# Own plans for the last four iterations of the chunk pipeline, with the idle first-FFN half of `hs` lent to late second-FFN chunks

A Trainium2 kernel in raw Bass, reviewed for correctness before it was run.

## The reference

~~~python
import numpy as np
import jax
import jax.numpy as jnp
def _softmax(x, axis=-1):
    return jax.nn.softmax(x, axis=axis)
def _gelu(x):
    return jax.nn.gelu(x, approximate=True)
def _silu(x):
    return jax.nn.silu(x)
def _sigmoid(x):
    return jax.nn.sigmoid(x)
def _layernorm(x, axis=-1, eps=1e-05):
    m = jnp.mean(x, axis=axis, keepdims=True)
    v = jnp.var(x, axis=axis, keepdims=True)
    return (x - m) / jnp.sqrt(v + eps)
def _scatter_add(tgt, idx, src, axis=0):
    return tgt.at[idx].add(src)
def _segment_sum(src, seg, n):
    return jax.ops.segment_sum(src, seg, n)
kernel_name = 'mk_macaron_d1_jaxref_r8_e6e42c'
def setup_inputs(seed: int=0):
    np.random.seed(seed)
    _w = jnp.asarray
    def _L0_attn_setup():
        import jax, jax.numpy as jnp
        import numpy as np
        H = 128
        D_IN = 256
        N = 16
        K = 4
        R = 128
        EPS = 1e-06
        def _rmsnorm(x, w):
            var = jnp.mean(jnp.square(x), axis=-1, keepdims=True)
            return x * jax.lax.rsqrt(var + EPS) * w
        def _selective_scan(x, dt, Bm, Cm, A_log, D_param):
            A = -jnp.exp(A_log)
            def step(h, inp):
                dt_t, B_t, C_t, x_t = inp
                dA = jnp.exp(dt_t[..., None] * A[None])
                h = dA * h + (dt_t * x_t)[..., None] * B_t[:, None, :]
                y = jnp.einsum('bdn,bn->bd', h, C_t)
                return (h, y)
            B_, L_, d = x.shape
            h0 = jnp.zeros((B_, d, A.shape[1]), jnp.float32)
            xs = (dt.swapaxes(0, 1), Bm.swapaxes(0, 1), Cm.swapaxes(0, 1), x.swapaxes(0, 1))
            _, ys = jax.lax.scan(step, h0, xs)
            return ys.swapaxes(0, 1) + D_param * x
        key = jax.random.key(seed)
        ks = jax.random.split(key, 12)
        B, L = (2, 256)
        s = lambda *sh: 1.0 / np.sqrt(sh[-1])
        inp = {'x': jax.random.normal(ks[0], (B, L, H), jnp.float32), 'norm_w': jnp.ones((H,), jnp.float32), 'in_proj_w': jax.random.normal(ks[1], (2 * D_IN, H), jnp.float32) * s(H), 'conv_w': jax.random.normal(ks[2], (D_IN, 1, K), jnp.float32) * s(K), 'conv_b': jnp.zeros((D_IN,), jnp.float32), 'x_proj_w': jax.random.normal(ks[3], (R + 2 * N, D_IN), jnp.float32) * s(D_IN), 'dt_proj_w': jax.random.normal(ks[4], (D_IN, R), jnp.float32) * D_IN ** (-0.5), 'dt_proj_b': jax.random.uniform(ks[5], (D_IN,), jnp.float32, 0.001, 0.1), 'A_log': jnp.log(jnp.broadcast_to(jnp.arange(1, N + 1, dtype=jnp.float32), (D_IN, N))), 'D_param': jnp.ones((D_IN,), jnp.float32), 'out_proj_w': jax.random.normal(ks[6], (H, D_IN), jnp.float32) * s(D_IN)}
        return inp
    _L0_attn_in = _L0_attn_setup()
    def _L0_ffn_setup():
        import jax, jax.numpy as jnp
        import numpy as np
        H = 128
        I = 128
        E = 8
        key = jax.random.key(seed)
        ks = jax.random.split(key, 8)
        s = 0.02
        x = jax.random.normal(ks[0], (4, 256, H), dtype=jnp.float32)
        Wg = jax.random.normal(ks[1], (H, E), dtype=jnp.float32) * s
        bg = jnp.zeros((E,), dtype=jnp.float32)
        W1 = jax.random.normal(ks[2], (E, H, I), dtype=jnp.float32) * s
        b1 = jnp.zeros((E, I), dtype=jnp.float32)
        W2 = jax.random.normal(ks[3], (E, I, H), dtype=jnp.float32) * s
        b2 = jnp.zeros((E, H), dtype=jnp.float32)
        return {'x': x, 'Wg': Wg, 'bg': bg, 'W1': W1, 'b1': b1, 'W2': W2, 'b2': b2}
    _L0_ffn_in = _L0_ffn_setup()
    _d = {'L0_attn_x': _L0_attn_in['x'], 'L0_attn_norm_w': _L0_attn_in['norm_w'], 'L0_attn_in_proj_w': _L0_attn_in['in_proj_w'], 'L0_attn_conv_w': _L0_attn_in['conv_w'], 'L0_attn_conv_b': _L0_attn_in['conv_b'], 'L0_attn_x_proj_w': _L0_attn_in['x_proj_w'], 'L0_attn_dt_proj_w': _L0_attn_in['dt_proj_w'], 'L0_attn_dt_proj_b': _L0_attn_in['dt_proj_b'], 'L0_attn_A_log': _L0_attn_in['A_log'], 'L0_attn_D_param': _L0_attn_in['D_param'], 'L0_attn_out_proj_w': _L0_attn_in['out_proj_w'], 'L0_ffn_Wg': _L0_ffn_in['Wg'], 'L0_ffn_bg': _L0_ffn_in['bg'], 'L0_ffn_W1': _L0_ffn_in['W1'], 'L0_ffn_b1': _L0_ffn_in['b1'], 'L0_ffn_W2': _L0_ffn_in['W2'], 'L0_ffn_b2': _L0_ffn_in['b2']}
    _x0 = _d['L0_attn_x']
    _d['L0_attn_x'] = jax.random.normal(jax.random.fold_in(jax.random.key(seed), 1), (32, 256, 128), dtype=_x0.dtype)
    del _x0
    return _d
def reference(L0_attn_x, L0_attn_norm_w, L0_attn_in_proj_w, L0_attn_conv_w, L0_attn_conv_b, L0_attn_x_proj_w, L0_attn_dt_proj_w, L0_attn_dt_proj_b, L0_attn_A_log, L0_attn_D_param, L0_attn_out_proj_w, L0_ffn_Wg, L0_ffn_bg, L0_ffn_W1, L0_ffn_b1, L0_ffn_W2, L0_ffn_b2):
    def _L0_attn_ref(x, norm_w, in_proj_w, conv_w, conv_b, x_proj_w, dt_proj_w, dt_proj_b, A_log, D_param, out_proj_w):
        import jax, jax.numpy as jnp
        import numpy as np
        H = 128
        D_IN = 256
        N = 16
        K = 4
        R = 128
        EPS = 1e-06
        def _rmsnorm(x, w):
            var = jnp.mean(jnp.square(x), axis=-1, keepdims=True)
            return x * jax.lax.rsqrt(var + EPS) * w
        def _selective_scan(x, dt, Bm, Cm, A_log, D_param):
            A = -jnp.exp(A_log)
            def step(h, inp):
                dt_t, B_t, C_t, x_t = inp
                dA = jnp.exp(dt_t[..., None] * A[None])
                h = dA * h + (dt_t * x_t)[..., None] * B_t[:, None, :]
                y = jnp.einsum('bdn,bn->bd', h, C_t)
                return (h, y)
            B_, L_, d = x.shape
            h0 = jnp.zeros((B_, d, A.shape[1]), jnp.float32)
            xs = (dt.swapaxes(0, 1), Bm.swapaxes(0, 1), Cm.swapaxes(0, 1), x.swapaxes(0, 1))
            _, ys = jax.lax.scan(step, h0, xs)
            return ys.swapaxes(0, 1) + D_param * x
        residual = x
        xn = _rmsnorm(x, norm_w)
        xz = xn @ in_proj_w.T
        x_path, z_path = jnp.split(xz, 2, axis=-1)
        xc = x_path.swapaxes(1, 2)
        xc = jax.lax.conv_general_dilated(xc, conv_w, window_strides=(1,), padding=[(K - 1, 0)], feature_group_count=D_IN, dimension_numbers=('NCH', 'OIH', 'NCH'))
        xc = xc + conv_b[None, :, None]
        x_path = jax.nn.silu(xc.swapaxes(1, 2))
        x_dbl = x_path @ x_proj_w.T
        dt_x, Bm, Cm = (x_dbl[..., :R], x_dbl[..., R:R + N], x_dbl[..., R + N:])
        dt = jax.nn.softplus(dt_x @ dt_proj_w.T + dt_proj_b)
        y = _selective_scan(x_path.astype(jnp.float32), dt.astype(jnp.float32), Bm.astype(jnp.float32), Cm.astype(jnp.float32), A_log.astype(jnp.float32), D_param.astype(jnp.float32))
        y = y.astype(x.dtype) * jax.nn.silu(z_path)
        return y @ out_proj_w.T + residual
    def _L0_ffn_ref(x, Wg, bg, W1, b1, W2, b2):
        import jax, jax.numpy as jnp
        import numpy as np
        H = 128
        I = 128
        E = 8
        B, S, Hd = x.shape
        xf = x.reshape(-1, Hd)
        logits = xf @ Wg + bg
        gates = jax.nn.softmax(logits, axis=-1)
        idx = jnp.argmax(gates, axis=-1)
        h = jax.nn.gelu(jnp.einsum('th,ehi->tei', xf, W1) + b1, approximate=False)
        y = jnp.einsum('tei,eih->teh', h, W2) + b2
        out = jnp.take_along_axis(y, idx[:, None, None], axis=1)[:, 0, :]
        return out.reshape(B, S, Hd)
    x = L0_attn_x
    x = x + 0.5 * _L0_ffn_ref(_layernorm(x, axis=-1), L0_ffn_Wg, L0_ffn_bg, L0_ffn_W1, L0_ffn_b1, L0_ffn_W2, L0_ffn_b2)
    x = x + _L0_attn_ref(_layernorm(x, axis=-1), L0_attn_norm_w, L0_attn_in_proj_w, L0_attn_conv_w, L0_attn_conv_b, L0_attn_x_proj_w, L0_attn_dt_proj_w, L0_attn_dt_proj_b, L0_attn_A_log, L0_attn_D_param, L0_attn_out_proj_w)
    x = x + 0.5 * _L0_ffn_ref(_layernorm(x, axis=-1), L0_ffn_Wg, L0_ffn_bg, L0_ffn_W1, L0_ffn_b1, L0_ffn_W2, L0_ffn_b2)
    return x
_drawn_inputs = setup_inputs
def setup_inputs(seed=0):
    import zlib
    import numpy as np
    out = dict(_drawn_inputs(seed))
    spreads = {'L0_attn_norm_w': (1.0, 0.2),
     'L0_attn_conv_b': (0.0, 0.1),
     'L0_attn_D_param': (1.0, 0.2),
     'L0_ffn_bg': (0.0, 0.1),
     'L0_ffn_b1': (0.0, 0.8),
     'L0_ffn_b2': (0.0, 0.1)}
    factors = {'L0_attn_dt_proj_b': 8.0, 'L0_ffn_W1': 2.864}
    for name, (base, spread) in spreads.items():
        noise = np.random.default_rng([zlib.crc32(name.encode()), seed]).standard_normal(out[name].shape)
        drawn = base * np.exp(spread * noise) if base else spread * noise
        out[name] = jnp.asarray(drawn.astype(out[name].dtype))
    for name, factor in factors.items():
        out[name] = (out[name] * factor).astype(out[name].dtype)
    return out
~~~

## The kernel before

This version passed the check below.

Parts that the change does not touch are left out, as marked.

~~~python
from contextlib import ExitStack
import concourse.bass as bass
import numpy as np
from concourse import mybir
F32 = mybir.dt.float32
BF16 = mybir.dt.bfloat16
ALU = mybir.AluOpType
ACT = mybir.ActivationFunctionType
AX_X = mybir.AxisListType.X
P = 128
H = 128
L = 256
NTOK = 32 * L
CH = 2 * L
NB = CH // L
J = CH // P
NCH = NTOK // CH
DI = 256
HF = DI // P
N = 16
K = 4
R = 128
E = 8
BIG = 1.0e30
LN_EPS, RMS_EPS = 1e-5, 1e-6
NQ, GG, D32 = 4, 4, 32
SLOTS = 16
UN = 2 * SLOTS
FAR, A_TOP = 1.0e36, -1.0e-30
XR = 8
HR = 8
NA = 3
LEAD_X = 1
LEAD_P = 3
EXP_LN = "natural_log_exp_and_others"
FIRST, LAST = -4, NCH
LN_OFF = {0: 3, 1: -1}
BANK = {"ln_f1": 0, "z0": 0, "bc": 0, "dt0": 0, "gate_f2": 0, "ln_p": 0, "x0": 0,
        "gate_f1": 1, "z1": 1, "dt1": 1, "oh_f1": 1, "ln_f2": 1, "oh_f2": 1, "x1": 1, "out": None}
OFF = {"ln_f1": 3, "gate_f1": 3, "oh_f1": 3, "ln_p": 2, "x1": 2, "x0": 2, "z0": 1, "z1": 1, "bc": 1, "dt1": 1, "dt0": 1,
       "out": -1, "ln_f2": -1, "gate_f2": -1, "oh_f2": -1}
class Plan:
    def __init__(self, stages=(), w1=(), direct=(), w2=(), act=None, dve=None, pool=None, sp=None):
        self.pe_at = {name: (slot, k) for name, slot, k in stages}
        self.g_seq = [name for name, *_ in sorted(stages, key=lambda use: use[1:])]
        self.w1_order = sorted((s, k, w, e, off) for w, e, s, k, _, _, off in w1)
        self.w1_takes = sorted((s, k, w, e, off) for w, e, _, _, s, k, off in w1)
        self.direct, self.w2 = direct, w2
        self.act, self.dve, self.pool, self.sp = act or {}, dve or {}, pool or {}, sp or {}
    def w1_units(self, s, k):
        return [(w, e, off) for at, j, w, e, off in self.w1_order if (at, j) == (s, k)]
    def w1_copies(self, s, k):
        return [(w, e, off) for at, j, w, e, off in self.w1_takes if (at, j) == (s, k)]
    def direct_units(self, s, k):
        return [(w, e, off) for w, e, at, j, _, off in self.direct if (at, j) == (s, k)]
    def direct_gelus(self, s):
        return [(w, e, off) for w, e, _, _, at, off in self.direct if at == s]
    def w2_units(self, s, k):
        return [(w, e, off) for w, e, at, j, off in self.w2 if (at, j) == (s, k)]
def experts(*places):
    return list(zip(range(E), places))
STEADY = Plan(
    stages=[("ln_f1", 0, 0), ("gate_f1", 0, 2), ("z0", 1, 0), ("z1", 1, 2), ("out", 2, 2), ("bc", 4, 1), ("dt1", 5, 0),
            ("dt0", 5, 1), ("oh_f1", 5, 1), ("ln_f2", 9, 0), ("gate_f2", 10, 1), ("oh_f2", 12, 0), ("ln_p", 13, 0),
            ("x1", 14, 0), ("x0", 14, 1)],
    w1=[*[(0, e, *at, 3) for e, at in experts((8, 0, 8, 0), (9, 0, 9, 0), (10, 0, 10, 0), (10, 2, 10, 3), (10, 3, 10, 3),
                                              (11, 1, 11, 0), (12, 0, 12, 0), (12, 2, 13, 0))],
        *[(1, e, *at) for e, at in experts((14, 1, 14, 0, -1), (15, 0, 15, 0, -1), (15, 1, 15, 1, -1), (15, 3, 15, 3, -1),
                                           (1, 0, 0, 2, -2), (2, 0, 2, 1, -2), (3, 0, 3, 0, -2), (4, 1, 4, 1, -2))]],
    w2=[*[(0, e, s, 1, 2) for e, s in experts(5, 6, 7, 7, 8, 8, 9, 9)],
        *[(1, e, *at) for e, at in experts((13, 0, -2), (14, 1, -2), (15, 1, -2), (15, 2, -2), (0, 1, -3), (0, 1, -3),
                                           (1, 1, -3), (2, 1, -3))]],
    act={"silu": 3.0, "bc": 4.0, "dt1": 5.0, "dt0": 5.5, "soft": 6.0, "gelu_f2": [(10.5, -2)], "ln_f2": 9.5, "ln_p": 13.0,
         "taps": 14.0, "gelu_f1": 15.5},
    dve={"gate_f1": 1.25, "gated1": 1.25, "y_f2": [(3.5, -3)], "out": 3.25, "stats_f2": 4.0, "oh_f1": 7.0, "gated0": 9.5,
         "y_f1": 10.0, "stats_p": 10.5, "gate_f2": 11.0, "stats_f1": 12.0, "oh_f2": 12.0, "tap01": 15.0, "tap2": 15.5},
    pool={"root_f2": 5.5, "norm_f2": 6.0, "dt": 7.0, "dtx": 7.5, "root_p": 11.0, "norm_p": 11.0, "res_p": 12.5,
          "root_f1": 12.5, "norm_f1": 13.0},
    sp={"x_out": [(5, -3)], "x_in": 5, "bc": 5, "b0": 8, "dt": 8, "b1": 10, "c0": 10, "b2": 12, "c1": 12, "b3": 14,
        "dtx1": 14, "c2": 14, "dt1": 15, "c3": 15})
FILL = {
    -4: Plan(dve={"stats_f1": 0}, pool={"root_f1": 0, "norm_f1": 1}),
    -3: Plan(
        stages=[("ln_f1", 0, 0), ("gate_f1", 0, 1), ("oh_f1", 1, 0)],
        direct=[(0, e, 2 + e, 1, 2 + e, 3) for e in range(E)],
        w2=[(0, e, 4 + e, 2, 3) for e in range(E)],
        act={"ln_f1": 0}, dve={"gate_f1": 0, "oh_f1": 1, "stats_f1": 2}, pool={"root_f1": 0, "norm_f1": 1},
        sp={"x_in": 0}),
    -2: Plan(
        stages=[("ln_f1", 0, 0), ("gate_f1", 0, 1), ("oh_f1", 1, 0), ("ln_p", 6, 0), ("x1", 7, 0), ("x0", 7, 1)],
        direct=[(0, e, *at, 3) for e, at in experts((2, 1, 2), (3, 1, 3), (4, 1, 4), (5, 1, 5), (6, 1, 7), (8, 1, 8),
                                                    (9, 1, 9), (10, 1, 10))],
        act={"ln_f1": 0, "ln_p": 6, "taps": 7.5},
        dve={"gate_f1": 0, "y_f1": 1, "stats_p": 1.5, "oh_f1": 2, "stats_f1": 3, "tap01": 8, "tap2": 8.5},
        pool={"root_p": 1, "norm_p": 1.5, "res_p": 1.5, "root_f1": 5, "norm_f1": 6}, sp={"x_in": 0}),
    -1: Plan(
        stages=[("z1", 0, 0), ("z0", 0, 1), ("bc", 2, 0), ("dt1", 3, 0), ("dt0", 3, 1), ("ln_f1", 4, 0), ("gate_f1", 5, 0),
                ("oh_f1", 6, 0), ("ln_p", 10, 0), ("x1", 11, 0), ("x0", 11, 1)],
        w1=[(0, e, 7 + e, 1, 7 + e, 0, 3) for e in range(E)],
        w2=[(0, e, s, 1, 2) for e, s in experts(1, 1, 4, 4, 4, 5, 5, 5)],
        act={"silu": 0, "bc": 2, "dt1": 3, "dt0": 3, "soft": 3.5, "ln_f1": 4.5, "ln_p": 10.5, "taps": 11.5, "gelu_f1": 15.5},
        dve={"gate_f1": 5, "y_f1": 6, "stats_p": 6.5, "oh_f1": 7, "stats_f1": 8, "tap01": 12, "tap2": 12.5},
        pool={"dt": 4, "dtx": 4.5, "root_p": 6.5, "norm_p": 7, "res_p": 7, "root_f1": 9, "norm_f1": 10},
        sp={"x_in": 0, "bc": 2, "b0": 3, "b1": 3, "c0": 3, "b2": 4, "c1": 4, "b3": 5, "c2": 5, "c3": 5, "dt": 6, "dtx1": 7,
            "dt1": 7}),
}
FINAL = Plan(
    stages=[("out", 2, 2), ("ln_f2", 6, 0), ("gate_f2", 7, 0), ("oh_f2", 8, 0)],
    w1=[*[(1, 4 + k, *at, -2) for k, at in enumerate([(1, 0, 0, 2), (2, 0, 2, 0), (2, 1, 2, 2), (3, 0, 3, 0)])],
        *[(1, e, *at, -1) for e, at in experts((9, 0, 9, 1), (9, 2, 10, 1), (10, 2, 11, 1), (11, 2, 12, 1), (12, 2, 13, 1),
                                               (13, 2, 14, 0), (14, 1, 14, 2), (15, 1, 15, 0))]],
    w2=[*[(1, e, s, 1, -3) for e, s in zip(range(4, E), (0, 0, 1, 2))],
        *[(1, e, s, 1, -2) for e, s in experts(5, 6, 6, 7, 7, 8, 8, 9)]],
    act={"gelu_f2": [(3.5, -2), (15.5, -1)], "ln_f2": 6.0},
    dve={"gated1": 1.5, "out": 3.25, "y_f2": [(3.5, -3), (10.5, -2)], "stats_f2": 4.0, "gate_f2": 8.0, "oh_f2": 9.0,
         "gated0": 9.5},
    pool={"root_f2": 5.0, "norm_f2": 5.5}, sp={"x_out": [(5, -3), (12, -2)]})
DRAIN = Plan(
    stages=[("out", 1, 0), ("ln_f2", 4, 0), ("gate_f2", 5, 0), ("oh_f2", 6, 0)],
    direct=[(1, e, 7 + e, 1, 7 + e, -1) for e in range(E)],
    w2=[(1, 0, 0, 1, -2), (1, 1, 0, 1, -2), *[(1, e, 1, 1, -2) for e in range(2, E)],
        *[(1, e, 9 + e, 2, -1) for e in range(6)], (1, 6, 15, 1, -1), (1, 7, 15, 1, -1)],
    act={"ln_f2": 4.5},
    dve={"gated1": 0.5, "out": 1.5, "stats_f2": 2, "y_f2": [(3, -2), (15.5, -1)], "gate_f2": 5, "oh_f2": 6.5},
    pool={"root_f2": 2, "norm_f2": 2.5}, sp={"x_out": [(4, -2), (15, -1)]})
def plan_of(i):
    return {**FILL, NCH - 1: FINAL, NCH: DRAIN}.get(i, STEADY)
DIRECT = [(0, 0), (0, 1), (1, NCH - 1)]
RB = 1 + NA
IN_PY = [(0, 4), (0, 6)]
EARLY = {(15, 0): 2, (5, 1): 14}
EARLY_B = {2: (6, 7)}
D_AT = {(8, 1): 0, (10, 3): 1}
POOL_C = (1, 2, 5, 9, 14)
NP = len(POOL_C)
NV = UN - 2 * NP
def has(i, off):
    return 0 <= i + off < NCH
def g_uses(i, name):
    n = sum(BANK[use] == BANK[name] and has(k, OFF[use]) for k in range(FIRST, i) for use in plan_of(k).g_seq)
    seq = plan_of(i).g_seq
    return n + sum(BANK[use] == BANK[name] and has(i, OFF[use]) for use in seq[:seq.index(name)])
def in_py(plan, w, e):
    return plan is STEADY and (w, e) in IN_PY
def w1_uses(i, w, e, off):
    def count(k, order):
        return sum(has(k, off) and not in_py(plan_of(k), v, u) for *_, v, u, off in order)
    order = plan_of(i).w1_order
    at = [unit[2:] for unit in order].index((w, e, off))
    return sum(count(k, plan_of(k).w1_order) for k in range(FIRST, i)) + count(i, order[:at])
def direct_no(w, chunk, e):
    return E * DIRECT.index((w, chunk)) + e
def on_pool(s):
    return sum(m in POOL_C for m in range(s))
def on_dve(u):
    return sum(m // 2 not in POOL_C for m in range(u))
def place(s):
    return s // 8, s % 8 // 2, s % 2
class Iteration:
    def __init__(self, i0):
        self.i0 = i0
        self.plan = plan_of(i0)
    def has(self, off):
        return has(self.i0, off)
    def wait(self, eng, sem, off, each, k):
        n = each * (self.i0 + off) + k
        if n > 0:
            eng.wait_ge(sem, n)
    def wait_full(self, eng, g_full, name):
        eng.wait_ge(g_full[BANK[name]], g_uses(self.i0, name) + 1)
    def wait_read(self, eng, g_free, name):
        eng.wait_ge(g_free[BANK[name]], g_uses(self.i0, name) + 1)
    def wait_free(self, eng, g_free, name):
        n = g_uses(self.i0, name)
        if n > 0:
# ... lines 176 to 190 left out
def macaron_kernel(nc, x, winT, wx, wxT, wdtT, woT, norm_w, conv_w, conv_b, dt_b, a_log, d_param,
                   wg, bg, w1, b1, w2, b2, ident, rank, diag, block, bc_dram, out):
    dt_dram = nc.dram_tensor("dt_rows", (2, D32, HF, GG, CH), F32, kind="Internal").ap()
    dtx_dram = nc.dram_tensor("dtx_rows", (2, D32, HF, GG, CH), F32, kind="Internal").ap()
    with ExitStack() as ctx:
        def sb(name, shape, dt=F32):
            return ctx.enter_context(nc.sbuf_tensor(name, shape, dt))
        def psum(name, shape):
            return ctx.enter_context(nc.psum_tensor(name, shape, F32))
        def sem(name):
            return ctx.enter_context(nc.semaphore(name))
        X = sb("X", [P, XR * J, H])
# ... lines 203 to 211 left out
        A = sb("A", [P, HF, GG, NQ])
        D = sb("D", [P, HF])
# ... lines 214 to 217 left out
        W1 = sb("W1", [P, E, P])
        W2 = sb("W2", [P, E, H])
        b_part = sb("b_part", [3 * E, 2, P], BF16)
        Lm = sb("Lm", [3 * E, E, P], BF16)
# ... lines 222 to 239 left out
        ohT = sb("ohT", [3 * E, 2, 2, CH], BF16)
        hs = sb("hs", [P, 2, E, CH])
        xrT = sb("xrT", [P, CH])
        xs = sb("xs", [P, 2, HF, NB, L])
        zs = sb("zs", [P, 2, HF, CH])
        sp = sb("sp", [P, HF, CH])
        dt = sb("dt", [P, HF, NB, L])
        dtx = sb("dtx", [P, HF, CH])
# ... lines 248 to 260 left out
        G = [psum(f"G{b}", [P, CH]) for b in range(2)]
        PH = psum("PH", [P, CH])
        PY = psum("PY", [P, CH])
        Y = psum("Y", [P, CH])
        dA = [psum(f"dA{k}", [P, CH]) for k in range(NA)]
        Gb = [g[:, :].bitcast(BF16) for g in G]
        id_in = sem("id_in")
# ... lines 268 to 278 left out
        direct_full = sem("direct_full")
        direct_done = sem("direct_done")
        x_in = sem("x_in")
        x_out = sem("x_out")
        g_full = [sem(f"g{b}_full") for b in range(2)]
        g_free = [sem(f"g{b}_free") for b in range(2)]
# ... lines 285 to 292 left out
        ph_full = sem("ph_full")
        ph_free = sem("ph_free")
        py_full = sem("py_full")
        py_free = sem("py_free")
# ... lines 297 to 336 left out
        N_ZERO = 4
        N_MASK = 6
        N_SET = 4
        blk = ctx.enter_context(nc.Block())
        @blk.sync
        def _(sp_):
# ... lines 343 to 348 left out
            for dst, src in mask_parts:
                sp_.dma_start(dst, src).then_inc(mask_in, 16)
            sp_.dma_start(W1[:, :, :], w1.rearrange("e h i -> h e i")).then_inc(w1_in, 16)
            sp_.dma_start(W2[:, :, :], w2.rearrange("e i h -> i e h")).then_inc(w2_in, 16)
            for dst, src in rest:
                sp_.dma_start(dst, src).then_inc(rest_in, 16)
            def load_x(it):
                dst, src = X[:, it.tiles(4), :], xd[:, J * (it.i0 + 4):J * (it.i0 + 5), :]
                it.wait(sp_, x_out, 4 - XR, 16, 16)
                it.wait(sp_, x_in, 4, 16, 0)
                sp_.dma_start(dst, src).then_inc(x_in, 16)
            def store_x(it, off):
                dst, src = od[:, J * (it.i0 + off):J * (it.i0 + off + 1), :], X[:, it.tiles(off), :]
                it.wait(sp_, y_added[1], off, 1, 1)
                sp_.dma_start(dst, src).then_inc(x_out, 16)
            def store_bc(it):
                it.wait_read(sp_, g_free, "bc")
                sp_.dma_start(bc_dram[(it.i0 + 1) % 2], bcT[:, :]).then_inc(bc_stored, 16)
            def fetch_b(it, q):
# ... lines 368 to 398 left out
            def body(it):
                at = it.plan.sp
                for s in range(SLOTS):
                    for t, off in at.get("x_out", ()):
                        if t == s and it.has(off):
                            store_x(it, off)
                    if s == at.get("x_in") and it.has(4):
                        load_x(it)
                    if not it.has(1):
                        continue
                    if s == at.get("bc"):
                        store_bc(it)
                    if s == at.get("b0"):
# ... lines 412 to 421 left out
                    if s == at.get("dtx1"):
                        fetch_dtx(it, 1)
                    if s == at.get("dt1"):
                        fetch_dt(it, 1)
                    if s == at.get("c3"):
                        fetch_c(it, 3)
            schedule(body)
            sp_.wait_ge(x_out, 16 * NCH)
            sp_.wait_ge(bc_stored, 16 * NCH)
        @blk.tensor
        def _(pe):
            d_bank = [PH, *dA]
            def transposes(it, name, src):
                b = BANK[name]
                it.wait_free(pe, g_free, name)
                for j in range(J):
                    last = nc.tensor.transpose(G[b][:, P * j:P * (j + 1)], src(j), Id[:, :])
                last.then_inc(g_full[b], 1)
            def product(it, name, rows, terms):
                b = BANK[name]
                it.wait_free(pe, g_free, name)
                for k, (lhsT, rhs) in enumerate(terms):
                    last = nc.tensor.matmul(G[b][0:rows, :], lhsT, rhs, start=k == 0, stop=k == len(terms) - 1)
                last.then_inc(g_full[b], 1)
            def first_product(it, w, e, off):
                if not it.has(off):
                    return
                if e == 0:
                    made = it if off == LN_OFF[w] else it.before()
                    made.wait_read(pe, g_free, f"oh_f{w + 1}")
                if (w, e, it.i0 + off) == (0, 0, batched[0]):
                    pe.wait_ge(direct_done, E * batched[0])
                if in_py(it.plan, w, e):
                    it.wait(pe, y_added[0], off - 1, 1, 1)
                    it.wait(pe, py_free, 0, len(IN_PY), IN_PY.index((w, e)))
                    bank, full = PY, py_full
                else:
                    it.wait_unit(pe, ph_free, w, e, off, 0)
                    bank, full = PH, ph_full
                nc.tensor.matmul(bank[:, :], Lm[:, e, :], ohT[:, w, (it.i0 + off) % 2, :], start=True, stop=False)
                nc.tensor.matmul(bank[:, :], W1[:, e, :], xnT[:, w, :], start=False, stop=True).then_inc(full, 1)
            def direct_product(it, w, e, off):
                n = direct_no(w, it.i0 + off, e)
                if e == 0:
                    it.wait_read(pe, g_free, f"oh_f{w + 1}")
                if e == 0 and w == 1:
                    it.before().wait_unit(pe, ph_free, 1, E - 1, -1, 1)
                if n >= RB:
                    pe.wait_ge(direct_done, n - RB + 1)
                bank = d_bank[n % RB]
                nc.tensor.matmul(bank[:, :], Lm[:, e, :], ohT[:, w, (it.i0 + off) % 2, :], start=True, stop=False)
                nc.tensor.matmul(bank[:, :], W1[:, e, :], xnT[:, w, :], start=False, stop=True).then_inc(direct_full, 1)
            def second_product(it, w, e, off):
                if not it.has(off):
                    return
                if e == 0:
                    if w == 0:
                        it.wait(pe, y_added[1], -3, 1, 1) if it.has(-3) else it.wait(pe, y_added[0], off - 1, 1, 1)
                    else:
                        it.wait(pe, y_added[0], 2, 1, 1) if it.has(2) else it.wait(pe, y_added[1], off - 1, 1, 1)
                        if it.has(3):
                            it.wait(pe, py_free, 0, len(IN_PY), len(IN_PY))
                if (w, it.i0 + off) in DIRECT:
                    pe.wait_ge(direct_done, direct_no(w, it.i0 + off, e) + 1)
                else:
                    it.wait(pe, gelu[w], off - batched[w], 2, e // 4 + 1)
                for j in range(J):
                    if e == 0:
                        nc.tensor.matmul(PY[:, P * j:P * (j + 1)], ohT[:, w, (it.i0 + off) % 2, P * j:P * (j + 1)],
                                         b_part[:, 1, :], start=j == 0, stop=False)
                    last = nc.tensor.matmul(PY[:, P * j:P * (j + 1)], hs[:, w, e, P * j:P * (j + 1)], W2[:, e, :],
                                            start=False, stop=e == E - 1 and j == J - 1)
                last.then_inc(w2_done[w], 1)
            def sum_states(it, off, k):
                h, q, _ = place(2 * k)
                if k == 0:
                    it.wait(pe, out_read, off - 1, 1, 1)
                it.wait(pe, prod, off, NV, on_dve(4 * k + 4))
                it.wait(pe, prod_p, off, NP, on_pool(2 * k + 2))
                for g in range(GG):
                    last = nc.tensor.matmul(Y[D32 * g:D32 * (g + 1), :], Sel[:, :], hb[:, (2 * k + g // 2) % HR, g % 2],
                                            start=k == 0, stop=q == NQ - 1)
                last.then_inc(summed, 1)
            def combine():
                pe.wait_ge(rest_in, 16 * len(rest))
                for k in range(HF):
                    last = nc.tensor.matmul(Y[:, DI * k:DI * (k + 1)], Wx[:, P * k:P * (k + 1)], Wdt,
                                            start=True, stop=True)
                last.then_inc(combined, 1)
            def skip_term(it, h):
                if h == 1:
                    it.wait(pe, gated, 0, HF, 1)
                nc.tensor.matmul(Y[:, :], Dd[:, h, :], xs[:, it.i0 % 2, h].rearrange("p b l -> p (b l)"),
                                 start=h == 1, stop=False)
            def stages(it, s, at):
                def now(name):
                    return it.plan.pe_at.get(name) == (s, at) and it.has(OFF[name])
                for h in range(HF):
                    if now(f"x{h}"):
                        if h == 1:
                            it.wait_read(pe, g_free, "ln_p")
                        product(it, f"x{h}", P, [(Win[:, P * h:P * (h + 1)], xrT[:, :])])
                    if now(f"z{h}"):
                        product(it, f"z{h}", P, [(Wz[:, h, :], xrT[:, :])])
                if now("out"):
                    it.wait(pe, gated, -1, HF, HF)
                    for j in range(J):
                        for h in range(HF):
                            last = nc.tensor.matmul(Y[:, P * j:P * (j + 1)], y2[:, h, P * j:P * (j + 1)],
                                                    Wo[:, h, :], start=h == 0, stop=h == HF - 1)
                    last.then_inc(out_made, 1)
                xsc = xs[:, (it.i0 + 1) % 2].rearrange("p h b l -> p h (b l)")
                if now("bc"):
                    it.wait(pe, silu_x, 1, 1, 1)
                    product(it, "bc", 2 * N, [(Wbc[:, h, :], xsc[:, h, :]) for h in range(HF)])
                for h in range(HF):
                    if now(f"dt{h}"):
                        product(it, f"dt{h}", P, [(Wxdt[:, k, P * h:P * (h + 1)], xsc[:, k, :]) for k in range(HF)])
                for w in range(2):
# ... lines 541 to 543 left out
                    if now(f"gate_f{w + 1}"):
# ... lines 545 to 548 left out
                        for j in range(J):
                            last = nc.tensor.matmul(G[b][:, E * j:E * (j + 1)], xnT[:, w, P * j:P * (j + 1)],
                                                    Wg[:, :], start=True, stop=True)
                        last.then_inc(g_full[b], 1)
                    if now(f"oh_f{w + 1}"):
# ... lines 554 to 557 left out
                        for j in range(J):
                            last = nc.tensor.transpose(Gb[b][0:3 * E, P * j:P * (j + 1)],
                                                       oh[:, w, j].rearrange("p r e -> p (r e)"), Idb[:, :])
                        last.then_inc(g_full[b], 1)
                if now("ln_p"):
                    it.wait(pe, xr_ready, 2, 1, 1)
                    transposes(it, "ln_p", lambda j: xr[:, j, :])
            def body(it):
                if it.i0 == -3:
# ... lines 567 to 570 left out
                for s in range(SLOTS):
# ... lines 572 to 580 left out
                    if (it.i0, s) == (-2, 11):
                        combine()
                    stages(it, s, 0)
                    for unit in it.plan.w1_units(s, 0):
                        first_product(it, *unit)
                    for unit in it.plan.w2_units(s, 0):
                        second_product(it, *unit)
                    stages(it, s, 1)
                    if s == 0 and it.has(-1):
                        sum_states(it, -1, 7)
                    if s % 2 == 1 and s > 1 and it.has(0):
                        sum_states(it, 0, (s - 3) // 2)
                    for k in (1, 2, 3):
                        if (s, k) in D_AT and it.has(0):
                            skip_term(it, D_AT[s, k])
                        for unit in it.plan.w1_units(s, k):
                            first_product(it, *unit)
                        for unit in it.plan.direct_units(s, k):
                            direct_product(it, *unit)
                        for unit in it.plan.w2_units(s, k):
                            second_product(it, *unit)
                    stages(it, s, 2)
            schedule(body)
        @blk.scalar
        def _(act):
            def copy_out(it, name, dst, rows=P):
                b = BANK[name]
                it.wait_full(act, g_full, name)
                nc.scalar.copy(dst, G[b][0:rows, :]).then_inc(g_free[b], 1)
            def take_first(it, w, e, off):
                if not it.has(off):
                    return
                it.wait(act, w2_done[w], off - 1, E, e + 1)
                if in_py(it.plan, w, e):
                    it.wait(act, py_full, 0, len(IN_PY), IN_PY.index((w, e)) + 1)
                    nc.scalar.copy(hs[:, w, e, :], PY[:, :]).then_inc(py_free, 1)
                else:
                    it.wait_unit(act, ph_full, w, e, off, 1)
                    nc.scalar.copy(hs[:, w, e, :], PH[:, :]).then_inc(ph_free, 1)
            def take_units(it, s, k):
                for unit in it.plan.w1_copies(s, k):
                    take_first(it, *unit)
            def take_direct(it, w, e, off):
                n = direct_no(w, it.i0 + off, e)
                it.wait(act, w2_done[w], off - 1, E, e + 1)
                act.wait_ge(direct_full, n + 1)
                nc.scalar.activation(hs[:, w, e, :], [PH, *dA][n % RB][:, :], ACT.Gelu).then_inc(direct_done, 1)
            def gelus(it, w, s, off):
                if it.has(off):
                    it.wait_unit(act, ph_free, w, E - 1, off, 1)
                    if w == 0 and it.plan is STEADY:
                        it.wait(act, py_free, 0, len(IN_PY), len(IN_PY))
                for k in range(2):
                    if it.has(off):
                        a = hs[:, w, 4 * k:4 * (k + 1)].rearrange("p e t -> p (e t)")
                        nc.scalar.activation(a, a, ACT.Gelu).then_inc(gelu[w], 1)
                    if k == 0:
                        take_units(it, s, 3)
                        if w == 0 and it.has(off + 1) and it.next().plan is STEADY:
                            copy_out(it.next(), "ln_f1", xnT[:, 0, :])
                if it.has(off) and (it.plan, off) != (FINAL, -1):
                    nc.scalar.preload_act_table_set(EXP_LN)
            def make_decay(it, off, u):
                s = u // 2
                h, q, m = place(s)
                g = 2 * m + u % 2
                if s % 8 == 0 and u % 2 == 0:
                    it.wait(act, dt_in[h], off, 16, 16)
                last = [v for v in range(u) if v % NA == u % NA]
                if last:
                    back, v = 0, last[-1]
                else:
                    back, v = 1, [v for v in range(UN) if v % NA == u % NA][-1]
                if v // 2 in POOL_C:
                    it.wait(act, scan, off - back, UN, v + 1)
                else:
                    it.wait(act, prod, off - back, NV, on_dve(v + 1))
                nc.scalar.activation(dA[u % NA][:, :], dt_rep[:, h, g, :], ACT.Exp,
                                     scale=A[:, h, g, q:q + 1]).then_inc(decay, 1)
            def x_silu(it, c):
                it.wait(act, conv, 1, 2 * (K - 1), 2 * (K - 1))
                nc.scalar.activation(xs[:, c], xs[:, c], ACT.Silu).then_inc(silu_x, 1)
            def stages(it, t):
                c = (it.i0 + 1) % 2
                at = it.plan.act
                for w in range(2):
                    if t == at.get(f"ln_f{w + 1}") and it.has(LN_OFF[w]):
                        copy_out(it, f"ln_f{w + 1}", xnT[:, w, :])
                if t == at.get("ln_p") and it.has(2):
                    copy_out(it, "ln_p", xrT[:, :])
                if t == at.get("taps") and it.has(2):
                    it.wait(act, summed, 0, 8, 5)
# ... lines 673 to 678 left out
                if t == at.get("silu") and it.has(1):
                    it.wait(act, gated, -1, HF, HF)
                    x_silu(it, c)
                    for h in range(HF) if it.i0 >= 0 else (1, 0):
                        it.wait_full(act, g_full, f"z{h}")
                        b = BANK[f"z{h}"]
                        nc.scalar.activation(zs[:, c, h, :], G[b][:, :], ACT.Silu).then_inc(g_free[b], 1)
                    nc.scalar.preload_act_table_set(EXP_LN)
                if t == at.get("bc") and it.has(1):
                    it.wait(act, bc_stored, 1, 16, 0)
                    copy_out(it, "bc", bcT[:, :], 2 * N)
                for h in (1, 0):
                    if t != at.get(f"dt{h}") or not it.has(1):
                        continue
                    b = BANK[f"dt{h}"]
                    it.wait(act, dt_stored[h], 1, 16, 0)
                    it.wait_full(act, g_full, f"dt{h}")
                    nc.scalar.activation(dt[:, h].rearrange("p b l -> p (b l)"), G[b][:, :], ACT.Relu,
                                         bias=Bdt[:, h:h + 1])
                    nc.scalar.activation(sp[:, h, :], G[b][:, :], ACT.Abs, bias=Bdt[:, h:h + 1]) \
                        .then_inc(g_free[b], 1)
                if t == at.get("soft") and it.has(1):
                    it.wait_read(act, g_free, "dt0")
                    nc.scalar.activation(sp[:, :, :], sp[:, :, :], ACT.Exp, scale=-1.0).then_inc(soft, 1)
                    it.wait(act, soft, 1, 2, 1)
                    nc.scalar.activation(sp[:, :, :], sp[:, :, :], ACT.Ln, bias=1.0).then_inc(soft, 1)
                    if it.i0 == -1:
                        nc.scalar.activation(A[:, :, :, :], A[:, :, :, :], ACT.Exp).then_inc(a_exp, 1)
                for when, off in at.get("gelu_f2", ()):
                    if t == when:
                        gelus(it, 1, int(t), off)
                if t == at.get("gelu_f1"):
                    gelus(it, 0, int(t), 3)
            def body(it):
                for s in range(SLOTS):
                    if (it.i0, s) == (-2, 7):
                        act.wait_ge(rest_in, 16 * len(rest))
                    if (it.i0, s) == (-2, 11):
                        act.wait_ge(combined, 1)
                        nc.scalar.copy(Wxdt[:, :, :].rearrange("p k m -> p (k m)"), Y[:, :]).then_inc(combined, 1)
                    if (it.i0, s) == (-1, SLOTS - 1):
                        act.wait_ge(a_made, 1)
                        act.wait_ge(direct_done, E * batched[0])
                    stages(it, s)
                    for unit in it.plan.direct_gelus(s):
                        take_direct(it, *unit)
                    off, t = (s + LEAD_X) // SLOTS, (s + LEAD_X) % SLOTS
# ... lines 726 to 732 left out
                    for k in range(2):
                        if k:
                            stages(it, s + 0.5)
                        if (s, k) in EARLY and it.has(off):
                            make_decay(it, off, EARLY[s, k])
            schedule(body)
        @blk.vector
        def _(dve):
# ... lines 741 to 842 left out
            def one_hot_out(it, w):
                name = f"oh_f{w + 1}"
                b = BANK[name]
                it.wait(dve, w2_done[w], LN_OFF[w] - 2, E, 1)
                it.wait_full(dve, g_full, name)
                nc.vector.tensor_copy(ohT[:, w, (it.i0 + LN_OFF[w]) % 2, :], Gb[b][0:3 * E, 0:CH]) \
# ... lines 849 to 852 left out
            def gate_out(it, off, h):
                it.wait(dve, summed, off, 8, 4 * h + 4)
                nc.vector.tensor_tensor(y2[:, h, :], Y[:, :], zs[:, (it.i0 + off) % 2, h, :], ALU.mult) \
                    .then_inc(gated, 1)
            def stages(it, t):
                at = it.plan.dve
                if t == at.get("gated1") and it.has(-1):
# ... lines 860 to 862 left out
                for when, off in at.get("y_f2", ()):
                    if t == when and it.has(off):
                        it.wait(dve, w2_done[1], off, E, E)
                        add_to_x(X[:, it.tiles(off), :], PY, 0.5, y_added[1])
                if t == at.get("y_f1") and it.has(2):
                    it.wait(dve, w2_done[0], 2, E, E)
                    add_to_x(X[:, it.tiles(2), :], PY, 0.5, y_added[0])
                if t == at.get("gate_f1") and it.has(3):
# ... lines 871 to 912 left out
        def _(pool):
# ... lines 914 to 947 left out
            def normalize_p(it, off):
                it.wait(pool, rooted[2], off, 1, 1)
                if it.has(off - 1):
                    it.before().wait_read(pool, g_free, "ln_p")
                for j in range(J):
                    last = nc.gpsimd.tensor_scalar(xr[:, j:j + 1, :], X[:, it.tiles(off, j, 1), :], neg[:, 2, j:j + 1],
# ... lines 954 to 970 left out
            def product_c(it, off, s):
# ... lines 972 to 974 left out
                nc.gpsimd.tensor_tensor(hb[:, s % HR], hb[:, s % HR], cs[:, q, None, :].broadcast_to([P, 2, CH]),
                                        ALU.mult).then_inc(prod_p, 1)
            def stages(it, t):
                d = dt[:, :].rearrange("p h b l -> p h (b l)")
                at = it.plan.pool
# ... lines 980 to 993 left out
                if t == at.get("dt") and it.has(1):
                    it.wait(pool, soft, 1, 2, 2)
                    nc.gpsimd.tensor_tensor(d, d, sp[:, :, :], ALU.add).then_inc(dt_sum, 1)
                if t == at.get("dtx") and it.has(1):
                    it.wait(pool, dt_sum, 1, 1, 1)
# ... lines 999 to 1017 left out
def kernel(**inputs):
# ... lines 1019 to 1025 left out
    rank = np.tile(np.arange(E, 0, -1, dtype=np.float32), (P, J))
# ... lines 1027 to 1032 left out
    arrays = {
# ... lines 1034 to 1040 left out
        "wg": flat(v["L0_ffn_Wg"]), "bg": flat(np.tile(v["L0_ffn_bg"], (P, J))),
# ... lines 1042 to 1048 left out
    args = [nc.dram_tensor(f"in_{k}", a.shape, mybir.dt.from_np(a.dtype), kind="ExternalInput").ap()
            for k, a in arrays.items()]
    out = nc.dram_tensor("out_0", (NTOK, H), F32, kind="ExternalOutput").ap()
    bc_dram = nc.dram_tensor("bc_rows", (2, 2 * N, CH), F32, kind="Internal").ap()
# ... lines 1053 to 1056 left out
~~~

## The change

After iteration 12 no chunk of the first FFN enters the pipeline, so its half of `hs` and its PE and ScalarE time fall idle while the second FFN still trails. The change replaces the FINAL and DRAIN plans by plans for iterations 13 to 16, those for 13 to 15 built by `tail` from the steady plan. In those for 13 to 15, all eight second-FFN experts of a chunk are computed in the iteration that normalizes it, their Gelu runs at its end, and the second products follow in the next iteration. From chunk 12 on, even chunks use `hs[:, 0]` and odd ones `hs[:, 1]`; `hs_of` and `hs_before` name the half and its previous user.

~~~diff
--- before.py
+++ after.py
@@ -44,9 +44,9 @@
         self.pe_at = {name: (slot, k) for name, slot, k in stages}
         self.g_seq = [name for name, *_ in sorted(stages, key=lambda use: use[1:])]
         self.w1_order = sorted((s, k, w, e, off) for w, e, s, k, _, _, off in w1)
         self.w1_takes = sorted((s, k, w, e, off) for w, e, _, _, s, k, off in w1)
-        self.direct, self.w2 = direct, w2
+        self.w1, self.direct, self.w2 = w1, direct, w2
         self.act, self.dve, self.pool, self.sp = act or {}, dve or {}, pool or {}, sp or {}
     def w1_units(self, s, k):
         return [(w, e, off) for at, j, w, e, off in self.w1_order if (at, j) == (s, k)]
     def w1_copies(self, s, k):
@@ -103,29 +103,40 @@
         pool={"dt": 4, "dtx": 4.5, "root_p": 6.5, "norm_p": 7, "res_p": 7, "root_f1": 9, "norm_f1": 10},
         sp={"x_in": 0, "bc": 2, "b0": 3, "b1": 3, "c0": 3, "b2": 4, "c1": 4, "b3": 5, "c2": 5, "c3": 5, "dt": 6, "dtx1": 7,
             "dt1": 7}),
 }
-FINAL = Plan(
-    stages=[("out", 2, 2), ("ln_f2", 6, 0), ("gate_f2", 7, 0), ("oh_f2", 8, 0)],
-    w1=[*[(1, 4 + k, *at, -2) for k, at in enumerate([(1, 0, 0, 2), (2, 0, 2, 0), (2, 1, 2, 2), (3, 0, 3, 0)])],
-        *[(1, e, *at, -1) for e, at in experts((9, 0, 9, 1), (9, 2, 10, 1), (10, 2, 11, 1), (11, 2, 12, 1), (12, 2, 13, 1),
-                                               (13, 2, 14, 0), (14, 1, 14, 2), (15, 1, 15, 0))]],
-    w2=[*[(1, e, s, 1, -3) for e, s in zip(range(4, E), (0, 0, 1, 2))],
-        *[(1, e, s, 1, -2) for e, s in experts(5, 6, 6, 7, 7, 8, 8, 9)]],
-    act={"gelu_f2": [(3.5, -2), (15.5, -1)], "ln_f2": 6.0},
-    dve={"gated1": 1.5, "out": 3.25, "y_f2": [(3.5, -3), (10.5, -2)], "stats_f2": 4.0, "gate_f2": 8.0, "oh_f2": 9.0,
-         "gated0": 9.5},
-    pool={"root_f2": 5.0, "norm_f2": 5.5}, sp={"x_out": [(5, -3), (12, -2)]})
-DRAIN = Plan(
-    stages=[("out", 1, 0), ("ln_f2", 4, 0), ("gate_f2", 5, 0), ("oh_f2", 6, 0)],
-    direct=[(1, e, 7 + e, 1, 7 + e, -1) for e in range(E)],
-    w2=[(1, 0, 0, 1, -2), (1, 1, 0, 1, -2), *[(1, e, 1, 1, -2) for e in range(2, E)],
-        *[(1, e, 9 + e, 2, -1) for e in range(6)], (1, 6, 15, 1, -1), (1, 7, 15, 1, -1)],
-    act={"ln_f2": 4.5},
-    dve={"gated1": 0.5, "out": 1.5, "stats_f2": 2, "y_f2": [(3, -2), (15.5, -1)], "gate_f2": 5, "oh_f2": 6.5},
-    pool={"root_f2": 2, "norm_f2": 2.5}, sp={"x_out": [(4, -2), (15, -1)]})
+def tail(**parts):
+    plan = dict(
+        stages=[("z0", 1, 0), ("z1", 1, 2), ("out", 2, 2), ("bc", 4, 1), ("dt1", 5, 0), ("dt0", 5, 1), ("ln_f2", 7, 0),
+                ("gate_f2", 7, 2), ("oh_f2", 9, 0), ("ln_p", 13, 0), ("x1", 14, 0), ("x0", 14, 1)],
+        w1=[(1, e, *at, -1) for e, at in experts((10, 0, 11, 0), (10, 2, 11, 2), (11, 2, 12, 0), (12, 0, 13, 0), (12, 2, 13, 2),
+                                                 (13, 2, 14, 0), (14, 1, 15, 0), (15, 0, 15, 1))],
+        act={**STEADY.act, "ln_f2": 7.0, "gelu_f2": [(15.5, -1)]},
+        dve={**STEADY.dve, "gate_f2": 8.5, "oh_f2": 9.5},
+        pool={**STEADY.pool, "root_f2": 5.0, "norm_f2": 5.5}, sp=STEADY.sp)
+    for name, part in parts.items():
+        plan[name] = {**plan[name], **part} if isinstance(part, dict) else [*plan.get(name, []), *part]
+    return Plan(**plan)
+FINAL = tail(w2=[(1, e, s, 1, -2) for e, s in experts(1, 1, 2, 2, 3, 3, 4, 4)], dve={"y_f2": [(5.0, -2)]},
+             sp={"x_out": [(7, -2)]})
+TAIL = {
+    NCH - 3: tail(w1=[u for u in STEADY.w1 if u[0] == 1 and u[-1] == -2], w2=STEADY.w2,
+                  act={"gelu_f2": [(10.5, -2), (15.5, -1)]}),
+    NCH - 2: tail(w2=[*[(1, e, s, 1, -3) for e, s in zip(range(4, E), (0, 0, 1, 2))],
+                      *[(1, e, s, 1, -2) for e, s in experts(5, 6, 6, 7, 7, 8, 8, 9)]],
+                  dve={"y_f2": [(3.5, -3), (10.0, -2)]}, sp={"x_out": [(5, -3), (12, -2)]}),
+    NCH - 1: FINAL,
+    NCH: Plan(
+        stages=[("out", 1, 0), ("ln_f2", 4, 0), ("gate_f2", 5, 0), ("oh_f2", 6, 0)],
+        direct=[(1, e, 7 + e, 1, 7 + e, -1) for e in range(E)],
+        w2=[*[(1, e, s, 1, -2) for e, s in experts(0, 0, 1, 1, 1, 4, 5, 6)],
+            *[(1, e, 9 + e, 2, -1) for e in range(6)], (1, 6, 15, 1, -1), (1, 7, 15, 1, -1)],
+        act={"ln_f2": 4.5},
+        dve={"gated1": 0.5, "out": 1.5, "stats_f2": 2, "gate_f2": 5, "oh_f2": 6.5, "y_f2": [(7, -2), (15.5, -1)]},
+        pool={"root_f2": 2, "norm_f2": 2.5}, sp={"x_out": [(8, -2), (15, -1)]}),
+}
 def plan_of(i):
-    return {**FILL, NCH - 1: FINAL, NCH: DRAIN}.get(i, STEADY)
+    return {**FILL, **TAIL}.get(i, STEADY)
 DIRECT = [(0, 0), (0, 1), (1, NCH - 1)]
 RB = 1 + NA
 IN_PY = [(0, 4), (0, 6)]
 EARLY = {(15, 0): 2, (5, 1): 14}
@@ -147,8 +158,14 @@
         return sum(has(k, off) and not in_py(plan_of(k), v, u) for *_, v, u, off in order)
     order = plan_of(i).w1_order
     at = [unit[2:] for unit in order].index((w, e, off))
     return sum(count(k, plan_of(k).w1_order) for k in range(FIRST, i)) + count(i, order[:at])
+def hs_of(w, chunk):
+    return 0 if w == 0 or (chunk >= NCH - 4 and chunk % 2 == 0) else 1
+def hs_before(w, chunk):
+    if w == 0 or chunk < NCH - 4:
+        return w, chunk - 1
+    return (0, NCH - 1) if chunk == NCH - 4 else (1, chunk - 2)
 def direct_no(w, chunk, e):
     return E * DIRECT.index((w, chunk)) + e
 def on_pool(s):
     return sum(m in POOL_C for m in range(s))
@@ -488,9 +505,9 @@
                 for j in range(J):
                     if e == 0:
                         nc.tensor.matmul(PY[:, P * j:P * (j + 1)], ohT[:, w, (it.i0 + off) % 2, P * j:P * (j + 1)],
                                          b_part[:, 1, :], start=j == 0, stop=False)
-                    last = nc.tensor.matmul(PY[:, P * j:P * (j + 1)], hs[:, w, e, P * j:P * (j + 1)], W2[:, e, :],
+                    last = nc.tensor.matmul(PY[:, P * j:P * (j + 1)], hs[:, hs_of(w, it.i0 + off), e, P * j:P * (j + 1)], W2[:, e, :],
                                             start=False, stop=e == E - 1 and j == J - 1)
                 last.then_inc(w2_done[w], 1)
             def sum_states(it, off, k):
                 h, q, _ = place(2 * k)
@@ -606,34 +623,38 @@
             def copy_out(it, name, dst, rows=P):
                 b = BANK[name]
                 it.wait_full(act, g_full, name)
                 nc.scalar.copy(dst, G[b][0:rows, :]).then_inc(g_free[b], 1)
+            def hs_free(w, chunk, e):
+                v, c = hs_before(w, chunk)
+                if c >= 0:
+                    act.wait_ge(w2_done[v], E * c + e + 1)
             def take_first(it, w, e, off):
                 if not it.has(off):
                     return
-                it.wait(act, w2_done[w], off - 1, E, e + 1)
+                hs_free(w, it.i0 + off, e)
                 if in_py(it.plan, w, e):
                     it.wait(act, py_full, 0, len(IN_PY), IN_PY.index((w, e)) + 1)
-                    nc.scalar.copy(hs[:, w, e, :], PY[:, :]).then_inc(py_free, 1)
+                    nc.scalar.copy(hs[:, hs_of(w, it.i0 + off), e, :], PY[:, :]).then_inc(py_free, 1)
                 else:
                     it.wait_unit(act, ph_full, w, e, off, 1)
-                    nc.scalar.copy(hs[:, w, e, :], PH[:, :]).then_inc(ph_free, 1)
+                    nc.scalar.copy(hs[:, hs_of(w, it.i0 + off), e, :], PH[:, :]).then_inc(ph_free, 1)
             def take_units(it, s, k):
                 for unit in it.plan.w1_copies(s, k):
                     take_first(it, *unit)
             def take_direct(it, w, e, off):
                 n = direct_no(w, it.i0 + off, e)
-                it.wait(act, w2_done[w], off - 1, E, e + 1)
+                hs_free(w, it.i0 + off, e)
                 act.wait_ge(direct_full, n + 1)
-                nc.scalar.activation(hs[:, w, e, :], [PH, *dA][n % RB][:, :], ACT.Gelu).then_inc(direct_done, 1)
+                nc.scalar.activation(hs[:, hs_of(w, it.i0 + off), e, :], [PH, *dA][n % RB][:, :], ACT.Gelu).then_inc(direct_done, 1)
             def gelus(it, w, s, off):
                 if it.has(off):
                     it.wait_unit(act, ph_free, w, E - 1, off, 1)
                     if w == 0 and it.plan is STEADY:
                         it.wait(act, py_free, 0, len(IN_PY), len(IN_PY))
                 for k in range(2):
                     if it.has(off):
-                        a = hs[:, w, 4 * k:4 * (k + 1)].rearrange("p e t -> p (e t)")
+                        a = hs[:, hs_of(w, it.i0 + off), 4 * k:4 * (k + 1)].rearrange("p e t -> p (e t)")
                         nc.scalar.activation(a, a, ACT.Gelu).then_inc(gelu[w], 1)
                     if k == 0:
                         take_units(it, s, 3)
                         if w == 0 and it.has(off + 1) and it.next().plan is STEADY:
~~~

## The check

The check is the build for the chip, then a run in the instruction-level simulator with its race detector on. The run must end, and the outputs must be finite and agree with the reference within bounds. The ways it can end:

A. it passes
B. a data race: two accesses to the same memory (SBUF, PSUM or DRAM) that nothing orders, a PSUM bank conflict among them
C. a semaphore race: a wait that different increments can meet, or an increment or clear that is not ordered with a wait and can change what the wait sees
D. deadlock or hang: instructions wait on each other for ever, whether the build finds the cycle, the simulator stops, or the run times out
E. NaN or inf turns up in an output or on the way
F. wrong values: finite, but they differ from the reference by more than the check allows
G. a read of memory that was never written or still holds another tile's data, or an access out of bounds
H. the build refuses the kernel: no space, an operand or instruction that the hardware rules do not allow, or a check of the builder such as low-precision accumulation
I. the chip stops the program with an error

## The review, before the run

NCH is 16. Iterations -4 to 12 keep their plans, and 13 to 16 get new ones. In iteration 13 `has(3)` is false, but `has(2)` and `has(1)` are true: chunk 15 still needs `ln_p`, `x1` and `x0` there.

**hs.** Chunks 12 and 14 use half 0; chunks 13 and 15 use half 1. `hs_before` gives (0,15) for 12, (1,11) for 13, (1,12) for 14 and (1,13) for 15. Each is the true previous user, and `hs_free` waits for `E*c+e+1`. For earlier chunks the wait equals the old one. Safe.

**Unit coverage.** First products: iteration 13 does chunk 11 experts 4–7 and all of chunk 12; 14 does chunk 13; 15 does chunk 14; 16 does chunk 15 directly. Second products: 10 (4–7) and 11 (0–3), then 11 (4–7) and 12, then 13, then 14 and 15. Each unit occurs once and in order, so the `w2_done[1]` and `gelu[1]` counts hold.

**PY.** Chunk 12 expert 0 in iteration 14 waits for `y_added[1]` >= 12, met by `y_f2` at (3.5,-3). Chunks 13, 14 and 15 wait for 13, 14 and 15, each met by an earlier add. The `x_out` entries cover 10 to 15.

**ohT.** `one_hot_out` waits for the first second product of the chunk two back (89 for chunk 13, 97 for 14, 105 for 15). Safe.

**G banks.** In the tail plan bank 0 runs z0, bc, dt0, gate_f2, ln_p, x0, and bank 1 runs z1, dt1, ln_f2, oh_f2, x1. No two uses of a bank share a place, and `g_uses` is computed from the same plan.

**Gelu at 15.5.** The take at (15,1) must precede stage 15.5. The steady plan already relies on that, with takes at (15,1) and then (15,3). `gelu_f1` at 15.5 with `has(3)` false only calls `take_units(it, 15, 3)`, which is empty.

**PH hand-over.** This deserves the least trust. PH is one bank, and `it.wait_unit(pe, ph_free, w, e, off, 0)` makes each first product wait until ScalarE has copied the one before. The tail places, PE then ScalarE copy, are: e0 (10,0)/(11,0), e1 (10,2)/(11,2), e2 (11,2)/(12,0), e3 (12,0)/(13,0), e4 (12,2)/(13,2), e5 (13,2)/(14,0), e6 (14,1)/(15,0), e7 (15,0)/(15,1).

Through e3 the copies depend on decays and on work of earlier PE slots, so PE only stalls. Expert 4 is different. At (12,2) PE needs e3's copy, which ScalarE issues at (13,0). In ScalarE's `body`, `stages(it, s)` runs at the top of the slot, and the takes can only follow it. The tail inherits `"ln_p": 13.0` from `STEADY.act`, so slot 13 starts with `copy_out(it, "ln_p", xrT[:, :])`. That call waits for `g_full[0]`.

PE makes that increment in the `ln_p` transposes at `("ln_p", 13, 0)`, which come after (12,2) in PE's program order. So PE waits at e4 for ScalarE's copy of e3, and ScalarE waits before that copy for PE's `ln_p`. Only `take_first` increments `ph_free`, so nothing breaks the cycle.

The condition is live in iteration 13: 13 + 2 = 15 is below 16, so `it.has(2)` holds on both engines. In 14 and 15 it is false. The steady plan also copies at (13,0), but its next PH product is at (14,1), after PE's `ln_p`. The old FINAL ran where `ln_p` was absent.

The same check at `taps` 14.0 passes: e6 at (14,1) comes after x0 in `stages(it, s, 1)`, so e5's copy at (14,0) can be reached.

Numerics, shapes and dtypes are unchanged. No memory is added, and no read of unwritten data appears.

Chances: A 6%, B 3%, C 1%, D 86%, E 0.5%, F 2%, G 0.5%, H 0.7%, I 0.3%.

Forecast: D

## The result

The version deadlocked.

~~~text
DeadlockException: Deadlock detected!
simulate(): machine quiescent with 13 timeline(s) still parked — deadlock:
  core 0 I-10983: parked on SemWait { wait: SyncWait { sync_type: semaphore, id: 175, ant_name: Some("decay"), wait_mode: sem_ge_imm, wait_value: Some(445), wait_reg: None }, receive_overhead_ns: 11 }
  core 0 I-13068: parked on SemWait { wait: SyncWait { sync_type: semaphore, id: 180, ant_name: Some("summed"), wait_mode: sem_ge_imm, wait_value: Some(110), wait_reg: None }, receive_overhead_ns: 35 }
  core 0 I-13070: parked on DeviceAcquire { device: Engine { engine: Pool, component: WAIT_STAGE }, role: OTHER, parts: DeviceParts { mask: 65535, mode: 0 } }
  core 0 I-4604: parked on DeviceAcquire { device: Engine { engine: PE, component: WAIT_STAGE }, role: OTHER, parts: DeviceParts { mask: 65535, mode: 0 } }
  core 0 I-4604: parked on SemWait { wait: SyncWait { sync_type: semaphore, id: 139, ant_name: Some("ph_free"), wait_mode: sem_ge_imm, wait_value: Some(186), wait_reg: None }, receive_overhead_ns: 29 }
  core 0 I-4605: parked on DeviceAcquire { device: Engine { engine: PE, component: WAIT_STAGE }, role: OTHER, parts: DeviceParts { mask: 65535, mode: 0 } }
  core 0 I-4607: parked on DeviceAcquire { device: Engine { engine: PE, component: WAIT_STAGE }, role: OTHER, parts: DeviceParts { mask: 65535, mode: 0 } }
  core 0 I-7349: parked on SemWait { wait: SyncWait { sync_type: semaphore, id: 116, ant_name: Some("g0_full"), wait_mode: sem_ge_imm, wait_value: Some(105), wait_reg: None }, receive_overhead_ns: 8 }
  core 0 I-7351: parked on DeviceAcquire { device: Engine { engine: Activation, component: WAIT_STAGE }, role: OTHER, parts: DeviceParts { mask: 65535, mode: 0 } }
  core 0 I-844: parked on SemWait { wait: SyncWait { sync_type: semaphore, id: 175, ant_name: Some("decay"), wait_mode: sem_ge_imm, wait_value: Some(448), wait_reg: None }, receive_overhead_ns: 0 }
  Core 0: PE waits for ACT, ACT waits for PE.
  Core 0: PE is stuck at I-4604 (Matmult, kernel.py:478): ph_free (Sem139) is 185 and must be >= 186. ACT I-7352 (TensorCopy, kernel.py:640) would add 1, but comes 2 instructions after I-7349, where ACT is stuck; 20 more instructions would add to it.
  Core 0: ACT is stuck at I-7349 (TensorCopy, kernel.py:626): g0_full (Sem116) is 104 and must be >= 105. PE I-4611 (Matmult, kernel.py:455) would add 1, but comes 6 instructions after I-4604, where PE is stuck; 7 more instructions would add to it.
[cut]
~~~

## The repair

A later version passed the same check. Against the failing version:

~~~diff
--- before.py
+++ after.py
@@ -102,20 +102,20 @@
         dve={"gate_f1": 5, "y_f1": 6, "stats_p": 6.5, "oh_f1": 7, "stats_f1": 8, "tap01": 12, "tap2": 12.5},
         pool={"dt": 4, "dtx": 4.5, "root_p": 6.5, "norm_p": 7, "res_p": 7, "root_f1": 9, "norm_f1": 10},
         sp={"x_in": 0, "bc": 2, "b0": 3, "b1": 3, "c0": 3, "b2": 4, "c1": 4, "b3": 5, "c2": 5, "c3": 5, "dt": 6, "dtx1": 7,
             "dt1": 7}),
 }
 def tail(**parts):
     plan = dict(
         stages=[("z0", 1, 0), ("z1", 1, 2), ("out", 2, 2), ("bc", 4, 1), ("dt1", 5, 0), ("dt0", 5, 1), ("ln_f2", 7, 0),
                 ("gate_f2", 7, 2), ("oh_f2", 9, 0), ("ln_p", 13, 0), ("x1", 14, 0), ("x0", 14, 1)],
-        w1=[(1, e, *at, -1) for e, at in experts((10, 0, 11, 0), (10, 2, 11, 2), (11, 2, 12, 0), (12, 0, 13, 0), (12, 2, 13, 2),
-                                                 (13, 2, 14, 0), (14, 1, 15, 0), (15, 0, 15, 1))],
+        w1=[(1, e, *at, -1) for e, at in experts((10, 0, 11, 0), (10, 2, 11, 2), (11, 2, 12, 0), (12, 0, 12, 2), (13, 2, 14, 0),
+                                                 (14, 1, 14, 2), (14, 3, 15, 0), (15, 0, 15, 1))],
         act={**STEADY.act, "ln_f2": 7.0, "gelu_f2": [(15.5, -1)]},
         dve={**STEADY.dve, "gate_f2": 8.5, "oh_f2": 9.5},
         pool={**STEADY.pool, "root_f2": 5.0, "norm_f2": 5.5}, sp=STEADY.sp)
     for name, part in parts.items():
         plan[name] = {**plan[name], **part} if isinstance(part, dict) else [*plan.get(name, []), *part]
     return Plan(**plan)
 FINAL = tail(w2=[(1, e, s, 1, -2) for e, s in experts(1, 1, 2, 2, 3, 3, 4, 4)], dve={"y_f2": [(5.0, -2)]},
              sp={"x_out": [(7, -2)]})
 TAIL = {
~~~

## Why

The fault is the `w1` list in `tail`, read together with two entries beside it: `("ln_p", 13, 0)` in its `stages` and `"ln_p": 13.0`, inherited through `**STEADY.act`. The list puts expert 3 at `(12, 0, 13, 0)` and expert 4 at `(12, 2, 13, 2)`; in each, the PE place comes first and the ScalarE copy place second.

**Order in iteration 13.** PE issues expert 3 at (12,0), then expert 4 at (12,2), then the `ln_p` transposes at (13,0). ScalarE starts slot 13 with `stages(it, s)`, which runs `copy_out(it, "ln_p", xrT[:, :])`. Its copy of expert 3 at (13,0) comes after that.

**Who waits.** PE at expert 4 waits in `it.wait_unit(pe, ph_free, w, e, off, 0)` for ScalarE's copy of expert 3. ScalarE stands before that copy, in `copy_out`, waiting for the `g_full[0]` increment of `ln_p`. PE makes that increment only after expert 4. Neither can move.

**Count of `ph_free`.** Iteration -1 uses PH 8 times. Iterations 0 to 12 use it 13 × 6 = 78 times for the first FFN, since two experts go to PY. They use it 12 × 4 = 48 and 11 × 4 = 44 times for the second. That is 178. Iteration 13 adds chunk 11's experts 4–7, giving 182, and chunk 12's experts 0–3, giving 186. Expert 4 therefore needs 186. With expert 3 not copied the value is 185, as reported. The "20 more instructions" are experts 4–7 of chunk 12 and eight each in iterations 14 and 15.

**Count of `g0_full`.** Bank 0 has 1, 3, 6 and 6 uses in iterations -3 to 0, and 7 in each of 1 to 12, which makes 100. Iteration 13 adds z0, bc, dt0 and gate_f2, giving 104. `ln_p` is the 105th. The seven later uses are x0 in 13, four in 14, and one each in 15 and 16.

The condition holds only in iteration 13: `it.has(2)` asks for chunk 15 there, and for chunks 16 and 17 in iterations 14 and 15.

**The repair** changes only the `w1` list. Expert 3's copy moves to (12,2), ahead of ScalarE's `ln_p`. Expert 4's product moves to (13,2), behind PE's `ln_p` transposes. Each move opens the cycle from one side; by the order of the code either alone would open this cycle, but neither was run alone. This is a cure: the wait now has an increment that can be reached, and no check is relaxed.

The moves of experts 5 and 6 follow from expert 4's copy going to (14,0), behind `taps` at 14.0. Expert 5 moves from (13,2) to (14,1), after both x products. Had it stayed, PE would wait there for a copy behind `taps`. If `taps` waits for those x products, that is a new cycle; the waits on bank x in `taps` are in lines left out, and this was not run. Experts 0, 1, 2 and 7 are unchanged.

`hs_of`, `hs_before` and the `w2` lists take no part in this cycle, and the repair leaves them as they are. It leaves the two `ln_p` entries as they are too, though the cycle runs through them.

The printed code does not settle which instructions fill every step between I-7349 and I-7352, or between I-4604 and I-4611.

## On a chip

Yes, the kernel would hang: each engine waits on a semaphore that the other raises only later in its own program. The code shows the cycle; the Trainium skill's "TensorE: Matmul & The Clock Gate" says that ScalarE's queue is strict FIFO and that PE reorders only weight loads ahead of matmuls, so neither engine can step past its wait. This was not run on a chip.

## The review in hindsight

The review was right in letter, place and mechanism. The deciding step was to list the eight PE and copy places and to lay the inherited ScalarE stages over them: "The tail inherits `"ln_p": 13.0` from `STEADY.act`, so slot 13 starts with `copy_out(it, "ln_p", xrT[:, :])`." With expert 4 at (12,2) before `ln_p` at (13,0) on PE, the cycle is closed.

It also checked when the condition is live, finding `has(2)` true in iteration 13 and false in 14 and 15, and said why the steady plan survives a copy at (13,0): its next PH product is at (14,1). The run agrees on both engines and both semaphores.

One gap is small. It gave no values for the two waits, though `w1_uses` and `g_uses` allow 186 and 105 to be counted by hand, and these match the tool. The call that copies at (13,0) lies in lines left out; the review's statement that it follows the slot's stages is borne out by the tool, which puts I-7352 after I-7349.

## What to carry to other kernels

When products and their copies are moved in a hand-written schedule over a single-buffered bank, write both engines' programs for each slot as one list, including stages inherited from another plan. For each product, find the copy that frees its bank, then every wait ahead of that copy on the copying engine. None of those waits may need, directly or through a third engine, something the producing engine issues after the product. Check the guards trip by trip, since a cycle that closes on a single trip, where an inherited stage is still live, is enough to hang the kernel.
